# A change to a kernel

A Trainium2 kernel in Tile for eight cores. Each change is traced through the code before it is run; then its result is given, and at the end why.

## The inputs

From the reference program:

~~~python
kernel_name = 'mk_macaron_d1_jaxref_r4_ecf8da'
~~~

The reference program's inputs, by name, type and shape, before any split over the cores:

~~~text
L0_attn_x: bfloat16 [2, 1024, 512]
L0_attn_w_q: bfloat16 [512, 512]
L0_attn_w_k: bfloat16 [512, 512]
L0_attn_w_v: bfloat16 [512, 512]
L0_attn_w_o: bfloat16 [512, 512]
L0_ffn_weight: bfloat16 [512, 512]
L0_ffn_bias: bfloat16 [512]
L0_ffn_ln_gamma: bfloat16 [512]
L0_ffn_ln_beta: bfloat16 [512]
~~~

## The kernel

This version passes the check below. Parts that the changes do not touch are left out, as marked.

~~~python
import numpy as np
import ml_dtypes
import concourse.bass as bass
import concourse.tile as tile
from concourse import mybir
from concourse.libnrt import ArmIdentity
from concourse.kernels.custom_comms.operand import get_peer_info
BF = mybir.dt.bfloat16
F32 = mybir.dt.float32
I16 = mybir.dt.int16
I32 = mybir.dt.int32
AF = mybir.ActivationFunctionType
AL = mybir.AluOpType
AX = mybir.AxisListType
ET = mybir.EngineType
SHIFT = 35.0
L_LO = 1e-25
L_HI = 1e33
LN_EPS = 1e-5
EPS_LL = 1e-10 / (1.0 + 1e-5)
HALF_LL = 0.5 * (1.0 + 1e-5) ** -0.5
SLOT = (0, 2, 1, 3)
SCALE = float(1.0 / np.sqrt(32.0))
def input_shard_spec():
    heads = (("core_b", "hbm"), None)
    return {
        "L0_attn_x": ("core_a", None, None),
        "L0_attn_w_q": heads,
        "L0_attn_w_k": heads,
        "L0_attn_w_v": heads,
    }
def _constants():
    ident = np.eye(128, dtype=np.float32)
# ... lines 34 to 43 left out
    cos = np.tile(np.cos(emb).T, (4, 1))
    sin = np.tile(np.sin(emb).T, (4, 1))
# ... lines 46 to 50 left out
_BY = {}
# ... lines 52 to 54 left out
def _peer(arm, r):
    dst = _BY[arm.logical - arm.logical % 8 + r].pa
    return get_peer_info(arm.pa, dst)
def kernel(tc, ins, outs):
# ... lines 59 to 64 left out
    with (
        tc.sbuf_pool(name="cpool", bufs=1) as cp,
        tc.sbuf_pool(name="wpool", bufs=1) as wp,
        tc.sbuf_pool(name="stat", bufs=4) as sp,
        tc.sbuf_pool(name="work", bufs=3) as wk,
        tc.sbuf_pool(name="probs", bufs=4) as pb,
        tc.psum_pool(name="psum", bufs=2) as pp,
    ):
        gat = [cp.tile([128, 4, 4, 128], BF, name=f"gat{t}") for t in range(2)]
        PW = [128, 64, 64]
        crecv = [cp.tile([128, 4, PW[p]], BF, name=f"crecv{p}") for p in range(3)]
        yrecv = [cp.tile([PW[p], 8, 512], BF, name=f"yrecv{p}") for p in range(3)]
        frecv = cp.tile([1, 8, 16], F32, name="frecv")
        crecv_x = cp.tile([128, 4, 256], BF, name="crecv_x")
        yrecv_x = cp.tile([128, 8, 2, 512], BF, name="yrecv_x")
        pid = nc.sync.partition_id()
        with tc.collective(
            replica_groups=[list(range(8))],
            shared_outs=[b[:] for b in (*gat, *crecv, *yrecv, frecv, crecv_x, yrecv_x)],
            sems=16,
        ) as cc:
            g_sem, c_sem, y_sem = cc.sems[0:2], cc.sems[2:5], (cc.sems[5:7], cc.sems[7:9], cc.sems[9:11])
            f_sem, cx_sem, yx_sem, g2_sem = cc.sems[11], cc.sems[12], cc.sems[13:15], cc.sems[15]
            def group_send(jobs, with_flag=False):
                total, ftotal = {}, set()
                for arm in tc.SwitchCoreId([ET.Pool], n=128):
                    me = arm.logical % 8
                    g, j = me // 4 * 4, me % 4
                    order = (j ^ 2, j ^ 3, j ^ 1, j) if SLOT[j] < 2 else (j ^ 1, j, j ^ 2, j ^ 3)
                    for k, (dst_of, src_of, recvs) in enumerate(jobs):
                        for r in order:
                            info = _peer(arm, g + r)
                            sem = next(sem for sem, senders, _ in recvs if j in senders)
                            cc.remote_dma(
                                dst_of(j), src_of(r), remote_sem=sem,
                                pid=info.peer_pid, routing_id=info.peer_routing_id,
                                dma_engine_mask=info.peer_dma_mask,
                            )
                        for q, (_, senders, _) in enumerate(recvs):
                            inc = sum(
                                bin(_peer(_BY[arm.logical - me + g + x], me).peer_dma_mask).count("1") for x in senders
                            )
                            total.setdefault((k, q), set()).add(inc)
                    if with_flag:
                        finc = 0
                        for r in range(8):
                            info = _peer(arm, r)
                            cc.remote_dma(
                                frecv[:, me, :], flag[:], remote_sem=f_sem, pid=info.peer_pid,
                                routing_id=info.peer_routing_id, dma_engine_mask=info.peer_dma_mask,
                            )
                            finc += bin(_peer(_BY[arm.logical - me + r], me).peer_dma_mask).count("1")
                        ftotal.add(finc)
                for k, (_, _, recvs) in enumerate(jobs):
                    for q, (sem, _, bufs) in enumerate(recvs):
                        assert len(total[k, q]) == 1, total
                        cc.wait_inc(sem, total[k, q].pop(), acquire=bufs, expected_ns=2200)
                if with_flag:
                    assert len(ftotal) == 1, ftotal
                    cc.wait_inc(f_sem, ftotal.pop(), acquire=[frecv[:]], expected_ns=2200)
            region = tc.manual_schedule(engines={ET.PE, ET.Activation, ET.DVE})
            region.__enter__()
            wf = wp.tile([128, 4, 512], BF, name="wf")
            wv_ = ins["L0_ffn_weight"].rearrange("(o p) f -> p o f", p=128)
            cst = cp.tile([128, 256], BF, name="cst")
# ... lines 130 to 133 left out
            xs = cp.tile([128, 2, 512], BF, name="xs")
            j = pid % 4
            nc.sync.dma_start(out=xs[:, 0, :], in_=x_d[bass.ds((j % 2) * 256 + (j // 2) * 128, 128), :])
            nc.sync.dma_start(out=xs[0:64, 1, :], in_=x_d[bass.ds(j * 64 + 512, 64), :])
            nc.sync.dma_start(out=xs[64:128, 1, :], in_=x_d[bass.ds(j * 64 + 768, 64), :])
            gb = cp.tile([8, 128], BF, name="gb")
            nc.sync.dma_start(out=gb[0:4, :], in_=ins["L0_ffn_ln_gamma"].rearrange("(a p) -> a p", p=128))
            nc.sync.dma_start(out=gb[4:8, :], in_=ins["L0_ffn_ln_beta"].rearrange("(a p) -> a p", p=128))
            brow0 = cp.tile([1, 512], BF, name="brow0")
            nc.sync.dma_start(out=brow0[:], in_=ins["L0_ffn_bias"].rearrange("(a p) -> a p", a=1))
            wqkv = wp.tile([128, 3, 512], BF, name="wqkv")
            for i, n in enumerate(("L0_attn_w_k", "L0_attn_w_q", "L0_attn_w_v")):
                nc.sync.dma_start(out=wqkv[:, i, :], in_=ins[n][:, :])
            trig = cp.tile([128, 2, 1024], F32, name="trig")
            tv = trig_d[:, :].rearrange("p (a t) -> p a t", a=2)
            for c in range(2):
                nc.sync.dma_start(out=trig[:, :, 512 * c : 512 * c + 512], in_=tv[:, :, 512 * c : 512 * c + 512])
            wo = wp.tile([128, 4, 512], BF, name="wo")
            nc.sync.dma_start(out=wo[:], in_=ins["L0_attn_w_o"].rearrange("(o p) f -> p o f", p=128))
            ident = cst[:, 0:128]
            rot = cst[:, 128:256]
            ones_f = cp.tile([128, 128], F32, name="ones_f")
            nc.vector.memset(ones_f[:], 1.0)
            ones_b = cp.tile([128, 128], BF, name="ones_b")
            nc.vector.memset(ones_b[:], 1.0)
            warm = cp.tile([128, 512], BF, name="warm_rhs")
            nc.vector.memset(warm[:], 0.0)
            eps_ll = cp.tile([128, 1], F32, name="eps_ll")
            nc.vector.memset(eps_ll[:], EPS_LL)
            eps_ln = cp.tile([128, 1], F32, name="eps_ln")
            nc.vector.memset(eps_ln[:], LN_EPS)
            nshift = cp.tile([128, 1], F32, name="nshift")
            nc.vector.memset(nshift[:], -SHIFT)
            mrow = cp.tile([128, 2, 128], BF, name="mrow")
# ... lines 168 to 170 left out
            vaug = cp.tile([128, 8, 4, 33], BF, name="vaug")
            nc.gpsimd.memset(vaug[:, :, :, 32:33], 1.0)
            def moments(src):
                n = src.shape[0]
                st = sp.tile([n, 6], F32, name="st", tag=f"st{n}")
                mv = sp.tile([n, 2], F32, name="mv", tag=f"mv{n}")
                nc.vector.bn_stats(st[:], src)
                nc.vector.bn_aggr(mv[:], st[:])
                return mv
            def rstd(mv, eps):
                n = mv.shape[0]
                rs = sp.tile([n, 1], F32, name="rs", tag=f"rs{n}")
                lnv = sp.tile([n, 1], F32, name="lnv", tag=f"lnv{n}")
                nc.scalar.activation(lnv[:], mv[:, 1:2], AF.Ln, bias=eps[0:n])
                nc.scalar.activation(rs[:], lnv[:], AF.Exp, scale=-0.5)
                return rs
            def ln_stats(src, eps):
                mv = moments(src)
                return mv, rstd(mv, eps)
            def dummy(n, where=None):
                if where is None:
                    where = pp.tile([128, 512], F32, name="warm", tag="big")[:]
                for _ in range(n):
                    nc.tensor.matmul(where, ones_b[:], warm[:], start=True, stop=True)
            def normed(src, mv, rs, tag):
                n = src.shape[0]
                xn = wk.tile([n, 512], BF, name="xn", tag=f"{tag}{n}", bufs=2)
                nc.vector.tensor_scalar(
                    out=xn[:], in0=src, scalar1=mv[:, 0:1], scalar2=rs[:], op0=AL.subtract, op1=AL.mult
                )
                return xn
            def transposed(xn, tag="m"):
                n = xn.shape[0]
                ps = pp.tile([128, 4, n], BF, name="t_ps", tag=tag)
                for ft in range(4):
                    nc.tensor.transpose(ps[:, ft, :], xn[:, ft * 128 : ft * 128 + 128], ident[0:n, 0:n])
                return ps
            def parts(xn, split, tag="m"):
                n = xn.shape[0]
                out = []
                for a, b in ((0, split), (split, 4)):
                    ps = pp.tile([128, b - a, n], BF, name="t_ps", tag=tag)
                    for ft in range(a, b):
                        nc.tensor.transpose(ps[:, ft - a, :], xn[:, ft * 128 : ft * 128 + 128], ident[0:n, 0:n])
                    out.append(ps)
                return out
            def normed_parts(src, mv, rs, split, tag):
                n = src.shape[0]
                xn = wk.tile([n, 512], BF, name="xn", tag=f"{tag}{n}", bufs=2)
                for c in (slice(0, 128 * split), slice(128 * split, 512)):
                    nc.vector.tensor_scalar(
                        out=xn[:, c], in0=src[:, c], scalar1=mv[:, 0:1], scalar2=rs[:], op0=AL.subtract, op1=AL.mult
                    )
                return xn
            brow = cp.tile([1, 512], BF, name="brow")
            nc.gpsimd.tensor_scalar(out=brow[:], in0=brow0[:], scalar1=0.5, scalar2=None, op0=AL.mult)
            asum = cp.tile([128, 3], F32, name="asum")
            junk = [wk.tile([128, 1024], BF, name=f"junk{i}", tag=f"junk{i}", bufs=1) for i in range(2)]
            wt_ps = []
            def w_transposes(os_):
                for o in os_:
                    for ft in range(4):
                        nc.tensor.transpose(
                            wt_ps[ft // 2][:, ft % 2, o * 128 : o * 128 + 128],
                            wf[:, o, ft * 128 : ft * 128 + 128], ident,
                        )
            def xt_evac(xt_ps):
                xt = wk.tile([128, 4, 128], BF, name="xt", tag="xt", bufs=2)
                for ft in range(4):
                    nc.scalar.activation(
                        xt[:, ft, :], xt_ps[:, ft, :], AF.Identity, scale=gcol[:, ft : ft + 1],
                        bias=gcol[:, 4 + ft : 5 + ft],
                    )
                return xt
            def ffn1(t, xt):
                for ft in range(4):
                    nc.tensor.matmul(ys[t][:], xt[:, ft, :], wt[:, ft, :], start=False, stop=(ft == 3))
            wti = wp.tile([128, 4, 512], I16, name="wti")
            wt = wp.tile([128, 4, 512], BF, name="wt")
            wT = wp.tile([128, 3, 4, 128], BF, name="wT")
            wR = wp.tile([128, 2, 4, 128], BF, name="wR")
            x1 = cp.tile([128, 2, 512], BF, name="x1")
            xn2t = [cp.tile([128, 4, 128], BF, name=f"xn2t{t}") for t in range(2)]
            g_job = [
                (lambda s: gat[0][:, SLOT[s]], lambda r: xn2t[0][:],
                 [(g_sem[0], (0, 2), [gat[0][:, 0:2]]), (g2_sem, (1, 3), [gat[0][:, 2:4]])]),
                (lambda s: gat[1][:, s], lambda r: xn2t[1][:], [(g_sem[1], range(4), [gat[1][:]])]),
            ]
            def rotated(i):
                src = wT[:, i].rearrange("p f (h a k) -> p (f h) a k", a=2, k=16)
                dst = wR[:, i].rearrange("p f (h a k) -> p (f h) a k", a=2, k=16)
                nc.vector.tensor_scalar(
                    out=dst[:, :, 0, :], in0=src[:, :, 1, :], scalar1=-1.0, scalar2=None, op0=AL.mult
                )
                nc.vector.tensor_copy(dst[:, :, 1, :], src[:, :, 0, :])
            ys = [pp.tile([128, 512], F32, name="y", tag="o") for _ in range(2)]
            spare = ys[1][:]
            dummy(7, spare)
            wt_ps += [pp.tile([128, 2, 512], BF, name="wt_ps", tag="big") for _ in range(2)]
            nc.scalar.activation(
# ... lines 271 to 278 left out
            tot = pp.tile([128, 4], F32, name="tot", tag="m")
            nc.tensor.matmul(tot[:, 0:3], ones_f[:], asum[:], start=True, stop=True)
            w_transposes((2, 3))
            winv = cp.tile([128, 3], F32, name="winv")
# ... lines 283 to 288 left out
            gb_ps = pp.tile([128, 8], BF, name="gb_ps", tag="m")
            nc.tensor.transpose(gb_ps[:], gb[:], cst[0:8, 0:8])
            nc.tensor.matmul(ys[0][:], ident, xs[:, 0, :], start=True, stop=False)
            gcol = cp.tile([128, 8], F32, name="gcol")
# ... lines 293 to 305 left out
            def clip(ft):
                nc.vector.tensor_scalar(
                    out=wt[:, ft, :], in0=wti[:, ft, :], scalar1=-1.0, scalar2=1.0, op0=AL.max, op1=AL.min
                )
            xt = wk.tile([128, 4, 128], BF, name="xt", tag="xt", bufs=2)
# ... lines 311 to 317 left out
            for ft in range(2, 4):
                nc.vector.tensor_scalar(
                    out=xt[:, ft, :], in0=xt_ps[1][:, ft - 2, :], scalar1=gcol[:, ft : ft + 1],
                    scalar2=gcol[:, 4 + ft : 5 + ft], op0=AL.mult, op1=AL.add,
                )
            clip(2)
            clip(3)
            dummy(1, spare)
            for ft in range(4):
                nc.tensor.matmul(ys[0][:], xt[:, ft, :], wt[:, ft, :], start=False, stop=(ft == 3))
            w_ps = [transposed(wqkv[:, i, :], "big") for i in range(2)]
            mv1 = moments(xs[:, 1, :])
            rs1 = rstd(mv1, eps_ll)
            mv2 = moments(ys[0][:])
            xn = normed(xs[:, 1, :], mv1, rs1, "xn")
            nc.scalar.copy(wT[:, 0], w_ps[0][:])
            rs2 = rstd(mv2, eps_ln)
            xn2 = normed_parts(ys[0][:], mv2, rs2, 3, "xn2")
            xt_ps = transposed(xn, "big")
            xt = wk.tile([128, 4, 128], BF, name="xt", tag="xt", bufs=2)
            def xt_part(fts):
                for ft in fts:
                    nc.scalar.activation(
                        xt[:, ft, :], xt_ps[:, ft, :], AF.Identity, scale=gcol[:, ft : ft + 1],
                        bias=gcol[:, 4 + ft : 5 + ft],
                    )
            xt_part((0, 1))
            dummy(2, spare)
            xt2_ps = parts(xn2, 3)
            nc.scalar.copy(xn2t[0][:, 0:3, :], xt2_ps[0][:])
            xt_part((2, 3))
            nc.vector.tensor_copy(xn2t[0][:, 3:4, :], xt2_ps[1][:])
            group_send(g_job[0:1])
            nc.tensor.matmul(ys[1][:], ident, xs[:, 1, :], start=True, stop=False)
            nc.tensor.matmul(ys[1][:], ones_b[0:1, :], brow[:], start=False, stop=False)
            ffn1(1, xt)
            w_psv = transposed(wqkv[:, 2, :], "m")
            nc.vector.tensor_copy(wT[:, 1], w_ps[1][:])
            rotated(0)
            nc.scalar.copy(wT[:, 2], w_psv[:])
            nc.scalar.copy(x1[:, 0, :], ys[0][:])
            woT = wp.tile([128, 4, 512], BF, name="woT")
            woC = wp.tile([128, 4, 512], BF, name="woC")
            x1C = cp.tile([128, 512], BF, name="x1C")
            wtg = wp.tile([128, 4, 512], BF, name="wtg")
            bcol = cp.tile([128, 4, 64], BF, name="bcol")
            nc.gpsimd.tensor_copy(
                bcol[:], gcol[:, 4:8].rearrange("p (a b) -> p a b", b=1).to_broadcast([128, 4, 64])
            )
            zb = cp.tile([64, 512], F32, name="zb")
            def prep_wo(half):
                w_ps = pp.tile([128, 2, 512], BF, name="wo_ps", tag="m")
                for o in range(4):
                    for f in range(2):
                        ft = 2 * half + f
                        nc.tensor.transpose(
                            w_ps[:, f, o * 128 : o * 128 + 128], wo[:, o, ft * 128 : ft * 128 + 128], ident
                        )
                cm_ps = pp.tile([128, 2], F32, name="cm_ps", tag="m")
                for f in range(2):
                    ft = 2 * half + f
                    for o in range(4):
                        nc.tensor.matmul(
                            cm_ps[:, f : f + 1], wo[:, o, ft * 128 : ft * 128 + 128], ones_b[:, 0:1],
                            start=(o == 0), stop=(o == 3),
                        )
                nc.vector.tensor_copy(woT[:, 2 * half : 2 * half + 2, :], w_ps[:])
                cm = sp.tile([128, 2], F32, name="cm")
                nc.vector.tensor_scalar(out=cm[:], in0=cm_ps[:], scalar1=1.0 / 512, scalar2=None, op0=AL.mult)
                return half, cm
            def centre_wo(state):
                half, cm = state
                for f in range(2):
                    ft = 2 * half + f
                    nc.vector.tensor_scalar(
                        out=woC[:, ft, :], in0=woT[:, ft, :], scalar1=cm[:, f : f + 1], scalar2=None, op0=AL.subtract
                    )
            def centre_x1():
                mv = moments(x1[:, 1, :])
                nc.vector.tensor_scalar(
                    out=x1C[:], in0=x1[:, 1, :], scalar1=mv[:, 0:1], scalar2=None, op0=AL.subtract
                )
            def prep_weight():
                for ft in range(4):
                    nc.vector.tensor_scalar(
                        out=wtg[:, ft, :], in0=wt[:, ft, :], scalar1=gcol[:, ft : ft + 1], scalar2=None, op0=AL.mult
                    )
            def prep_bias(z_ps, fts):
                if z_ps is None:
                    z_ps = pp.tile([64, 512], F32, name="z_ps", tag="m")
                    nc.tensor.matmul(z_ps[:], ones_b[0:1, 0:64], brow[:], start=True, stop=False)
                for ft in fts:
                    nc.tensor.matmul(z_ps[:], bcol[:, ft, :], wt[:, ft, :], start=False, stop=(ft == 3))
                if 3 in fts:
                    nc.vector.tensor_copy(zb[:], z_ps[:])
                return z_ps
            rotated(1)
            mv3 = moments(ys[1][:])
            rs3 = rstd(mv3, eps_ln)
            nmr = sp.tile([128, 1], F32, name="nmr")
            nc.vector.tensor_scalar(
                out=nmr[:], in0=mv3[:, 0:1], scalar1=rs3[:], scalar2=-1.0, op0=AL.mult, op1=AL.mult
            )
            xn2b = wk.tile([128, 512], BF, name="xn", tag="xn2128", bufs=2)
            nc.scalar.activation(xn2b[:], ys[1][:], AF.Identity, scale=rs3[:], bias=nmr[:])
            def send_tile1():
                xt2_ps = transposed(xn2b, "o")
                nc.scalar.copy(xn2t[1][:], xt2_ps[:])
                nc.scalar.copy(x1[:, 1, :], ys[1][:])
                group_send(g_job[1:2])
            qk = [cp.tile([128, 1024], BF, name="kT"), cp.tile([128, 1024], BF, name="qT")]
            kT, qT = qk
            pend = {}
            def proj(which, g):
                ps = pp.tile([128, 2, 256], F32, name="pj", tag="m" if g else "big")
                for a, w in enumerate((wT,) if g else (wT, wR)):
                    for ft in range(4):
                        if g < 2:
                            tok = gat[0][:, 2 * g : 2 * g + 2, ft, :]
                        else:
                            tok = gat[1][:, :, ft, 64 * (g - 2) : 64 * (g - 2) + 64]
                        nc.tensor.matmul(ps[:, a, :], w[:, which, ft, :], tok, start=(ft == 0), stop=(ft == 3))
                if g:
                    sb = wk.tile([128, 256], BF, name="pj_sb", tag="pj_sb")
                    if g == 1:
                        nc.scalar.copy(sb[:], ps[:, 0, :])
                    else:
                        nc.vector.tensor_copy(sb[:], ps[:, 0, :])
                    pend[which, g] = (ps, sb)
                else:
                    pend[which, g] = (ps, None)
            def rope(which, g):
                ps, sb = pend.pop((which, g))
                cs = slice(256 * g, 256 * g + 256)
                if sb is not None:
                    nc.tensor.matmul(ps[:, 1, :], rot, sb[:], start=True, stop=True)
                tmp = wk.tile([128, 2, 256], F32, name="tmp", tag="tmp")
                nc.vector.tensor_tensor(out=tmp[:], in0=ps[:, 0:2, :], in1=trig[:, :, cs], op=AL.mult)
                eng = nc.gpsimd if which == 0 else nc.vector
                eng.tensor_tensor(out=qk[which][:, cs], in0=tmp[:, 0, :], in1=tmp[:, 1, :], op=AL.add)
            def vproj(g, n=2):
                ps = pp.tile([128, 4, 128], F32, name="vps", tag="o" if g < 2 else "m")
                for k in range(n):
                    for ft in range(4):
                        if g < 2:
                            nc.tensor.matmul(
                                ps[:, k, :], gat[0][:, 2 * g + k, ft, :], wT[:, 2, ft, :],
                                start=(ft == 0), stop=(ft == 3),
                            )
                            continue
                        for b in range(2):
                            nc.tensor.matmul(
                                ps[64 * b : 64 * b + 64, k, :],
                                gat[1][:, 2 * k + b, ft, 64 * (g - 2) : 64 * (g - 2) + 64],
                                wT[:, 2, ft, :], start=(ft == 0), stop=(ft == 3),
                            )
                eng = nc.scalar.copy if g < 2 else nc.vector.tensor_copy
                eng(vaug[:, 2 * g : 2 * g + n, :, 0:32], ps[:, 0:n, :].rearrange("p k (h d) -> p k h d", h=4))
            PIECES = [[(0, 1), (2, 3)], [(4, 5)], [(6, 7)]]
            ctxT = [cp.tile([128, 256 * len(g)], BF, name=f"ctxT{p}") for p, g in enumerate(PIECES)]
            CHUNKS = {
# ... lines 479 to 481 left out
            UNITS = [(grp, kts, pair) for grp in CHUNKS for kts in CHUNKS[grp] for pair in range(2)]
            o_tiles = {}
            probs = {}
            def scores(i):
                grp, kts, pair = UNITS[i]
                s_ps = pp.tile([128, 2, 512], F32, name="s_ps", tag="big")
# ... lines 488 to 513 left out
                pt = pb.tile([128, 2, 512], BF, name="pt", tag="pt")
                nc.scalar.activation(pt[:, :, 0:col], s_ps[:, :, 0:col], AF.Exp, bias=nshift[:], scale=SCALE)
                probs[i] = (pt, segs)
            def open_bank(grp):
                if grp not in o_tiles:
                    bank = pp.tile([128, 512], F32, name="o_ps", tag="o")
                    o_tiles[grp] = [bank[:, 0:264].rearrange("p (a h d) -> p a h d", a=2, h=4), 0, bank]
            def weigh(i):
# ... lines 522 to 526 left out
                for kt, q, c0 in segs:
                    for hh in range(2):
# ... lines 529 to 534 left out
                        o_tiles[grp][1] += 1
            def keep_warm(grp, n):
                open_bank(grp)
                for _ in range(n):
                    nc.tensor.matmul(
                        o_tiles[grp][2][:, 264:512], ones_b[:], warm[:, 0:248], start=o_tiles[grp][1] == 0,
                        stop=o_tiles[grp][1] == 0,
                    )
            def to_ctx(cq, dst, split=1):
                n = cq.shape[1]
                c_ps = pp.tile([128, n, 128], BF, name="c_ps", tag="m")
                for i in range(n):
                    nc.tensor.transpose(c_ps[:, i, :], cq[:, i, :], ident)
                if split == 2:
                    nc.vector.tensor_copy(dst, c_ps[:, 0, :].rearrange("p (a t) -> p a t", a=2))
                else:
                    nc.vector.tensor_copy(dst.rearrange("p (n t) -> p n t", n=n), c_ps[:])
            eq = cp.tile([128, 4, 8], BF, name="eq")
            flag = cp.tile([1, 16], F32, name="flag")
            def normalise(k):
                grp = (2 * k, 2 * k + 1)
                o_ps = o_tiles[grp][0]
                ls = o_ps[:, :, :, 32:33]
                lc = sp.tile([128, 2, 4, 1], F32, name="lc", tag="lc")
                nc.vector.tensor_scalar(out=lc[:], in0=ls, scalar1=L_HI, scalar2=L_LO, op0=AL.min, op1=AL.max)
                rl = sp.tile([128, 2, 4, 1], F32, name="rl", tag="rl")
                nc.vector.reciprocal(rl[:], lc[:])
                cq = wk.tile([128, 2, 4, 32], BF, name="cq", tag="cq")
                nc.vector.tensor_tensor(
                    out=cq[:], in0=o_ps[:, :, :, 0:32], in1=rl[:].to_broadcast([128, 2, 4, 32]), op=AL.mult
                )
                nc.vector.tensor_tensor(
                    out=eq[:, k].rearrange("p (a b c) -> p a b c", a=2, c=1), in0=lc[:], in1=ls, op=AL.is_equal
                )
                pend["n", k] = cq
            def context(k):
                cq = pend.pop(("n", k))
                p = max(k - 1, 0)
                to_ctx(
                    cq[:].rearrange("p a h d -> p a (h d)"),
                    ctxT[p][:, 256 * (k % 2) : 256 * (k % 2) + 256] if p == 0 else ctxT[p][:],
                )
            def exact():
                ctx_x = cp.tile([128, 4, 256], BF, name="ctx_x")
                for q in range(8):
                    cqs = wk.tile([128, 1, 128], BF, name="cqs", tag="cqs", bufs=2)
                    nk = 128 * (q + 1)
                    qc = slice(128 * q, 128 * q + 128)
                    for h in range(4):
                        hp = slice(32 * h, 32 * h + 32)
                        s2 = pp.tile([128, 1024], F32, name="s2", tag="big")
# ... lines 586 to 588 left out
                        mx = sp.tile([128, 3], F32, name="mx", tag="mx", bufs=2)
# ... lines 590 to 595 left out
                        dg = wk.tile([128, 128], BF, name="dg", tag="dg", bufs=2)
# ... lines 597 to 599 left out
                        st = pp.tile([128, 1024], F32, name="sT", tag="big")
# ... lines 601 to 606 left out
                        pt = pb.tile([128, 1024], BF, name="ptx", tag="pt")
                        nc.scalar.activation(pt[:, 0:nk], st[:, 0:nk], AF.Exp, scale=SCALE)
                        o2 = pp.tile([128, 33], F32, name="o2", tag="m")
# ... lines 610 to 614 left out
                        r2 = sp.tile([128, 1], F32, name="r2", tag="r2", bufs=2)
# ... lines 616 to 621 left out
                    else:
                        r, col = 2 * (q % 2), 128 + 64 * (q // 2 - 2)
                        to_ctx(cqs[:], ctx_x[:, r : r + 2, col : col + 64], split=2)
                return ctx_x
            def piece_job(p):
                w = PW[p]
                def mine(r):
                    r = r if p else SLOT[r]
                    return ctxT[p][:, r * w : r * w + w]
                return (lambda s: crecv[p][:, s, :], mine, [(c_sem[p], range(4), [crecv[p][:]])])
            def project(cr, sel, t, part, o=None):
                n = cr.shape[2]
                if part == 0:
                    o = pp.tile([n, 512], F32, name="op", tag="m")
                    nc.tensor.matmul(o[:], sel, x1[:, t, :], start=True, stop=False)
                for s in ((0,), (1, 2, 3))[part]:
                    nc.tensor.matmul(o[:], cr[:, s, :], woT[:, s, :], start=False, stop=(s == 3))
                return o
            def tail_norm(o):
                n = o.shape[0]
                x2 = wk.tile([n, 512], BF, name="x2", tag=f"x2{n}", bufs=2)
                mv, rs = ln_stats(o[:], eps_ll)
                nc.vector.tensor_copy(x2[:], o[:])
                return x2, normed(x2[:], mv, rs, "xn")
            def tail_in(state):
                x2, xn = state
                n = x2.shape[0]
                y = pp.tile([n, 512], F32, name="y2", tag="o")
                nc.tensor.matmul(y[:], ones_b[0:1, 0:n], brow[:], start=True, stop=False)
                xt_ps = transposed(xn)
                xt = wk.tile([128, 4, n], BF, name="xt", tag=f"xt{n}", bufs=2)
                for ft in range(4):
                    gained(nc.vector, xt, xt_ps, ft)
                return x2, y, xt
            def gained(eng, xt, xt_ps, ft, base=0):
                if eng is nc.scalar:
                    nc.scalar.activation(
                        xt[:, ft, :], xt_ps[:, ft - base, :], AF.Identity, scale=gcol[:, ft : ft + 1],
                        bias=gcol[:, 4 + ft : 5 + ft],
                    )
                else:
                    eng.tensor_scalar(
                        out=xt[:, ft, :], in0=xt_ps[:, ft - base, :], scalar1=gcol[:, ft : ft + 1],
                        scalar2=gcol[:, 4 + ft : 5 + ft], op0=AL.mult, op1=AL.add,
                    )
            def tail_mm(state, fts):
                x2, y, xt = state
                for ft in fts:
                    nc.tensor.matmul(y[:], xt[:, ft, :], wt[:, ft, :], start=False, stop=(ft == 3))
            def tail_out(state):
                x2, y, xt = state
                n = x2.shape[0]
                yo = wk.tile([n, 512], BF, name="yo", tag=f"yo{n}", bufs=2)
                nc.vector.tensor_tensor(out=yo[:], in0=y[:], in1=x2[:], op=AL.add)
                return yo
            def project_of(p, part, o=None):
                return project(crecv[p], ident if p == 0 else cst[:, 64 * (p - 1) : 64 * p], min(p, 1), part, o)
            def centred(p):
                xT = wk.tile([128, 4, 64], BF, name="xT", tag="xT", bufs=2)
                sq = wk.tile([128, 4, 64], BF, name="sq", tag="sq", bufs=2)
                sel = cst[:, 64 * (p - 1) : 64 * p]
                x_ps = []
                for hf in range(2):
                    ps = pp.tile([128, 2, 64], F32, name="x_ps", tag="big")
                    for f in range(2):
                        cs = slice(128 * (2 * hf + f), 128 * (2 * hf + f) + 128)
                        nc.tensor.matmul(ps[:, f, :], x1C[:, cs], sel, start=True, stop=False)
                        for r in range(4):
                            nc.tensor.matmul(ps[:, f, :], woC[:, r, cs], crecv[p][:, r, :], start=False, stop=(r == 3))
                    x_ps.append(ps)
                for k in range(2):
                    nc.scalar.activation(sq[:, 2 * k : 2 * k + 2, :], x_ps[k][:], AF.Square)
                    nc.vector.tensor_copy(xT[:, 2 - 2 * k : 4 - 2 * k, :], x_ps[1 - k][:])
                return xT, sq
            def row_scale(sq):
                v_ps = pp.tile([64, 1], F32, name="v_ps", tag="o")
                for ft in range(4):
                    nc.tensor.matmul(v_ps[:], sq[:, ft, :], ones_b[:, 0:1], start=(ft == 0), stop=(ft == 3))
                lnv = sp.tile([64, 1], F32, name="lnv", tag="lnv64")
                rs = sp.tile([64, 1], F32, name="rs", tag="rs64")
                nc.scalar.activation(lnv[:], v_ps[:], AF.Ln, scale=1.0 / 512, bias=eps_ll[0:64])
                nc.scalar.activation(rs[:], lnv[:], AF.Exp, scale=-0.5)
                return rs
            def ffn2(xT, rs, o):
                z = wk.tile([64, 512], F32, name="z", tag="z", bufs=2)
                nc.vector.tensor_tensor(out=z[:], in0=o[:], in1=zb[:], op=AL.add)
                yo = wk.tile([64, 512], BF, name="yo", tag="yo64", bufs=2)
                y = [pp.tile([64, 256], F32, name="y2", tag="o") for _ in range(2)]
# ... lines 710 to 716 left out
                return yo
            def send_out(p, yo):
                for arm in tc.SwitchCoreId([ET.Pool, ET.SP], n=128):
                    me = arm.logical % 8
                    info = _peer(arm, 0)
                    slot = me if p else me // 4 * 4 + SLOT[me % 4]
                    if me:
                        cc.remote_dma(
                            yrecv[p][:, slot, :], yo[:], remote_sem=y_sem[p][me // 4], pid=info.peer_pid,
                            routing_id=info.peer_routing_id, dma_engine_mask=info.peer_dma_mask,
                        )
                    else:
                        t0 = (0, 512, 768)[p]
                        nc.sync.dma_start(out=out_d[0, t0 : t0 + PW[p], :], in_=yo[:])
            def store_out(p, batches=(0, 1)):
                w = PW[p]
                t0 = (0, 512, 768)[p]
                for arm in tc.SwitchCoreId([ET.Pool, ET.SP], n=128):
                    if arm.logical % 8:
                        continue
                    for b in batches:
                        lo = 1 - b
                        inc = sum(
                            bin(_peer(_BY[arm.logical + 4 * b + r], 0).peer_dma_mask).count("1")
                            for r in range(lo, 4)
                        )
                        got = yrecv[p][:, 4 * b + lo : 4 * b + 4, :]
                        cc.wait_inc(y_sem[p][b], inc, acquire=[got])
                        nc.sync.dma_start(
                            out=out_d[b, t0 + lo * w : t0 + 4 * w, :].rearrange("(j p) f -> p j f", p=w), in_=got
                        )
            H = {}
            fill = {
                0: lambda: H.update(w0=prep_wo(0)),
                1: lambda: (proj(0, 2), proj(1, 2)),
                2: lambda: (normalise(0), rope(0, 2), rope(1, 2)),
                3: lambda: (vproj(2), centre_wo(H["w0"])),
                4: lambda: (context(0), proj(0, 3)),
                5: lambda: (proj(1, 3), normalise(1)),
                6: lambda: (rope(0, 3), rope(1, 3)),
                7: lambda: (context(1), group_send([piece_job(0)])),
                8: lambda: vproj(3),
                9: lambda: (H.update(w1=prep_wo(1)), centre_wo(H["w1"])),
                10: lambda: H.update(a=project_of(0, 0)),
                11: lambda: (project_of(0, 1, H["a"]), normalise(2), H.update(a=tail_norm(H["a"]))),
                12: lambda: (context(2), group_send([piece_job(1)])),
                13: lambda: H.update(a=tail_in(H["a"])),
                14: lambda: (tail_mm(H["a"], (0, 1)), centre_x1()),
                15: lambda: (tail_mm(H["a"], (2, 3)), send_out(0, tail_out(H["a"])), store_out(0, (0,))),
                16: lambda: (keep_warm((6, 7), 2), prep_weight()),
                17: lambda: keep_warm((6, 7), 2),
                18: lambda: keep_warm((6, 7), 1),
            }
            proj(0, 0)
            proj(1, 0)
            rope(0, 0)
            rope(1, 0)
            proj(0, 1)
            proj(1, 1)
            send_tile1()
            scores(0)
# ... lines 778 to 793 left out
            cnt = pp.tile([1, 32], F32, name="cnt", tag="o")
            nc.tensor.matmul(cnt[:], ones_b[:, 0:1], eq[:].rearrange("p a b -> p (a b)"), start=True, stop=True)
            bad = sp.tile([1, 1], F32, name="bad")
# ... lines 797 to 806 left out
            anybad = sp.tile([1, 1], F32, name="anybad")
# ... lines 808 to 810 left out
            flag_i = sp.tile([1, 1], I32, name="flag_i")
            nc.vector.tensor_copy(flag_i[:], anybad[:])
            oC = project_of(2, 0)
            project_of(2, 1, oC)
            rsC = row_scale(sqC)
            send_out(2, ffn2(xC, rsC, oC))
            store_out(2)
            v = nc.values_load(flag_i[:])
            with tc.If(v > 0):
                ctx_x = exact()
                group_send([(lambda s: crecv_x[:, s, :], lambda r: ctx_x[:, r, :], [(cx_sem, range(4), [crecv_x[:]])])])
                y_x = cp.tile([128, 2, 512], BF, name="y_x")
                for t in range(2):
                    cr = crecv_x[:, :, 128 * t : 128 * t + 128]
                    o = project(cr, ident, t, 0)
                    project(cr, ident, t, 1, o)
                    st = tail_in(tail_norm(o))
                    tail_mm(st, range(4))
                    yt = tail_out(st)
                    nc.vector.tensor_copy(y_x[:, t, :], yt[:])
                for arm in tc.SwitchCoreId([ET.Pool, ET.SP], n=128):
                    me = arm.logical % 8
                    info = _peer(arm, 0)
                    cc.remote_dma(
                        yrecv_x[:, me], y_x[:], remote_sem=yx_sem[me // 4], pid=info.peer_pid,
                        routing_id=info.peer_routing_id, dma_engine_mask=info.peer_dma_mask,
                    )
                    if me == 0:
                        for b in range(2):
# ... lines 840 to 843 left out
                            got = yrecv_x[:, 4 * b : 4 * b + 4]
                            cc.wait_inc(yx_sem[b], inc, acquire=[got])
                            for r in range(4):
                                t0 = 128 * SLOT[r]
# ... lines 848 to 855 left out
~~~

## The check

Each version is built for the chip and then run in the instruction-level simulator with its race detector on. The run must end, and the outputs must be finite and agree with the reference within bounds. A version can fail by a data race, a semaphore race, a deadlock, NaN or inf, wrong values, a read of memory that it has not written, or a refusal by the build. The simulator fills memory that was never written with NaN and refuses most reads of bytes that still belong to an earlier tile. Tile gives a tile its slot at its first write; tiles of one tag take their slots in the order in which the code first writes them, while other ready work may be reordered; a deadlock over slots is found when the kernel is built.

## Change 1, to the kernel above

~~~diff
--- before.py
+++ after.py
@@ -70,7 +70,7 @@
         tc.sbuf_pool(name="probs", bufs=4) as pb,
         tc.psum_pool(name="psum", bufs=2) as pp,
     ):
-        gat = [cp.tile([128, 4, 4, 128], BF, name=f"gat{t}") for t in range(2)]
+        gat = [cp.tile([128, 4, 4, 128], BF, name="gat0"), cp.tile([128, 2, 4, 4, 64], BF, name="gat1")]
         PW = [128, 64, 64]
         crecv = [cp.tile([128, 4, PW[p]], BF, name=f"crecv{p}") for p in range(3)]
         yrecv = [cp.tile([PW[p], 8, 512], BF, name=f"yrecv{p}") for p in range(3)]
@@ -81,10 +81,10 @@
         with tc.collective(
             replica_groups=[list(range(8))],
             shared_outs=[b[:] for b in (*gat, *crecv, *yrecv, frecv, crecv_x, yrecv_x)],
-            sems=16,
+            sems=17,
         ) as cc:
             g_sem, c_sem, y_sem = cc.sems[0:2], cc.sems[2:5], (cc.sems[5:7], cc.sems[7:9], cc.sems[9:11])
-            f_sem, cx_sem, yx_sem, g2_sem = cc.sems[11], cc.sems[12], cc.sems[13:15], cc.sems[15]
+            f_sem, cx_sem, yx_sem, g2_sem, g3_sem = cc.sems[11], cc.sems[12], cc.sems[13:15], cc.sems[15], cc.sems[16]
             def group_send(jobs, with_flag=False):
                 total, ftotal = {}, set()
                 for arm in tc.SwitchCoreId([ET.Pool], n=128):
@@ -146,10 +146,10 @@
                 nc.sync.dma_start(out=wqkv[:, i, :], in_=ins[n][:, :])
             trig = cp.tile([128, 2, 1024], F32, name="trig")
             tv = trig_d[:, :].rearrange("p (a t) -> p a t", a=2)
-            for c in range(2):
-                nc.sync.dma_start(out=trig[:, :, 512 * c : 512 * c + 512], in_=tv[:, :, 512 * c : 512 * c + 512])
             wo = wp.tile([128, 4, 512], BF, name="wo")
+            nc.sync.dma_start(out=trig[:, :, 0:512], in_=tv[:, :, 0:512])
             nc.sync.dma_start(out=wo[:], in_=ins["L0_attn_w_o"].rearrange("(o p) f -> p o f", p=128))
+            nc.sync.dma_start(out=trig[:, :, 512:1024], in_=tv[:, :, 512:1024])
             ident = cst[:, 0:128]
             rot = cst[:, 128:256]
             ones_f = cp.tile([128, 128], F32, name="ones_f")
@@ -250,11 +250,12 @@
             wT = wp.tile([128, 3, 4, 128], BF, name="wT")
             wR = wp.tile([128, 2, 4, 128], BF, name="wR")
             x1 = cp.tile([128, 2, 512], BF, name="x1")
-            xn2t = [cp.tile([128, 4, 128], BF, name=f"xn2t{t}") for t in range(2)]
+            xn2t = [cp.tile([128, 4, 128], BF, name="xn2t0"), cp.tile([128, 2, 4, 64], BF, name="xn2t1")]
             g_job = [
                 (lambda s: gat[0][:, SLOT[s]], lambda r: xn2t[0][:],
                  [(g_sem[0], (0, 2), [gat[0][:, 0:2]]), (g2_sem, (1, 3), [gat[0][:, 2:4]])]),
-                (lambda s: gat[1][:, s], lambda r: xn2t[1][:], [(g_sem[1], range(4), [gat[1][:]])]),
+                (lambda s: gat[1][:, 0, s], lambda r: xn2t[1][:, 0], [(g_sem[1], range(4), [gat[1][:, 0]])]),
+                (lambda s: gat[1][:, 1, s], lambda r: xn2t[1][:, 1], [(g3_sem, range(4), [gat[1][:, 1]])]),
             ]
             def rotated(i):
                 src = wT[:, i].rearrange("p f (h a k) -> p (f h) a k", a=2, k=16)
@@ -326,36 +327,6 @@
             for ft in range(4):
                 nc.tensor.matmul(ys[0][:], xt[:, ft, :], wt[:, ft, :], start=False, stop=(ft == 3))
             w_ps = [transposed(wqkv[:, i, :], "big") for i in range(2)]
-            mv1 = moments(xs[:, 1, :])
-            rs1 = rstd(mv1, eps_ll)
-            mv2 = moments(ys[0][:])
-            xn = normed(xs[:, 1, :], mv1, rs1, "xn")
-            nc.scalar.copy(wT[:, 0], w_ps[0][:])
-            rs2 = rstd(mv2, eps_ln)
-            xn2 = normed_parts(ys[0][:], mv2, rs2, 3, "xn2")
-            xt_ps = transposed(xn, "big")
-            xt = wk.tile([128, 4, 128], BF, name="xt", tag="xt", bufs=2)
-            def xt_part(fts):
-                for ft in fts:
-                    nc.scalar.activation(
-                        xt[:, ft, :], xt_ps[:, ft, :], AF.Identity, scale=gcol[:, ft : ft + 1],
-                        bias=gcol[:, 4 + ft : 5 + ft],
-                    )
-            xt_part((0, 1))
-            dummy(2, spare)
-            xt2_ps = parts(xn2, 3)
-            nc.scalar.copy(xn2t[0][:, 0:3, :], xt2_ps[0][:])
-            xt_part((2, 3))
-            nc.vector.tensor_copy(xn2t[0][:, 3:4, :], xt2_ps[1][:])
-            group_send(g_job[0:1])
-            nc.tensor.matmul(ys[1][:], ident, xs[:, 1, :], start=True, stop=False)
-            nc.tensor.matmul(ys[1][:], ones_b[0:1, :], brow[:], start=False, stop=False)
-            ffn1(1, xt)
-            w_psv = transposed(wqkv[:, 2, :], "m")
-            nc.vector.tensor_copy(wT[:, 1], w_ps[1][:])
-            rotated(0)
-            nc.scalar.copy(wT[:, 2], w_psv[:])
-            nc.scalar.copy(x1[:, 0, :], ys[0][:])
             woT = wp.tile([128, 4, 512], BF, name="woT")
             woC = wp.tile([128, 4, 512], BF, name="woC")
             x1C = cp.tile([128, 512], BF, name="x1C")
@@ -381,10 +352,44 @@
                             cm_ps[:, f : f + 1], wo[:, o, ft * 128 : ft * 128 + 128], ones_b[:, 0:1],
                             start=(o == 0), stop=(o == 3),
                         )
+                return half, w_ps, cm_ps
+            def evac_wo(state):
+                half, w_ps, cm_ps = state
                 nc.vector.tensor_copy(woT[:, 2 * half : 2 * half + 2, :], w_ps[:])
                 cm = sp.tile([128, 2], F32, name="cm")
                 nc.vector.tensor_scalar(out=cm[:], in0=cm_ps[:], scalar1=1.0 / 512, scalar2=None, op0=AL.mult)
                 return half, cm
+            mv1 = moments(xs[:, 1, :])
+            rs1 = rstd(mv1, eps_ll)
+            mv2 = moments(ys[0][:])
+            xn = normed(xs[:, 1, :], mv1, rs1, "xn")
+            nc.scalar.copy(wT[:, 0], w_ps[0][:])
+            rs2 = rstd(mv2, eps_ln)
+            xn2 = normed_parts(ys[0][:], mv2, rs2, 3, "xn2")
+            xt_ps = transposed(xn, "big")
+            xt = wk.tile([128, 4, 128], BF, name="xt", tag="xt", bufs=2)
+            def xt_part(fts):
+                for ft in fts:
+                    nc.scalar.activation(
+                        xt[:, ft, :], xt_ps[:, ft, :], AF.Identity, scale=gcol[:, ft : ft + 1],
+                        bias=gcol[:, 4 + ft : 5 + ft],
+                    )
+            xt_part((0, 1))
+            dummy(2, spare)
+            xt2_ps = parts(xn2, 3)
+            nc.scalar.copy(xn2t[0][:, 0:3, :], xt2_ps[0][:])
+            xt_part((2, 3))
+            nc.vector.tensor_copy(xn2t[0][:, 3:4, :], xt2_ps[1][:])
+            group_send(g_job[0:1])
+            nc.tensor.matmul(ys[1][:], ident, xs[:, 1, :], start=True, stop=False)
+            nc.tensor.matmul(ys[1][:], ones_b[0:1, :], brow[:], start=False, stop=False)
+            w0 = prep_wo(0)
+            ffn1(1, xt)
+            w_psv = transposed(wqkv[:, 2, :], "m")
+            nc.vector.tensor_copy(wT[:, 1], w_ps[1][:])
+            rotated(0)
+            nc.scalar.copy(wT[:, 2], w_psv[:])
+            nc.scalar.copy(x1[:, 0, :], ys[0][:])
             def centre_wo(state):
                 half, cm = state
                 for f in range(2):
@@ -412,6 +417,7 @@
                     nc.vector.tensor_copy(zb[:], z_ps[:])
                 return z_ps
             rotated(1)
+            w0 = evac_wo(w0)
             mv3 = moments(ys[1][:])
             rs3 = rstd(mv3, eps_ln)
             nmr = sp.tile([128, 1], F32, name="nmr")
@@ -422,9 +428,10 @@
             nc.scalar.activation(xn2b[:], ys[1][:], AF.Identity, scale=rs3[:], bias=nmr[:])
             def send_tile1():
                 xt2_ps = transposed(xn2b, "o")
-                nc.scalar.copy(xn2t[1][:], xt2_ps[:])
+                for k in range(2):
+                    nc.scalar.copy(xn2t[1][:, k], xt2_ps[:, :, 64 * k : 64 * k + 64])
                 nc.scalar.copy(x1[:, 1, :], ys[1][:])
-                group_send(g_job[1:2])
+                group_send(g_job[1:3])
             qk = [cp.tile([128, 1024], BF, name="kT"), cp.tile([128, 1024], BF, name="qT")]
             kT, qT = qk
             pend = {}
@@ -435,7 +442,7 @@
                         if g < 2:
                             tok = gat[0][:, 2 * g : 2 * g + 2, ft, :]
                         else:
-                            tok = gat[1][:, :, ft, 64 * (g - 2) : 64 * (g - 2) + 64]
+                            tok = gat[1][:, g - 2, :, ft, :]
                         nc.tensor.matmul(ps[:, a, :], w[:, which, ft, :], tok, start=(ft == 0), stop=(ft == 3))
                 if g:
                     sb = wk.tile([128, 256], BF, name="pj_sb", tag="pj_sb")
@@ -468,7 +475,7 @@
                         for b in range(2):
                             nc.tensor.matmul(
                                 ps[64 * b : 64 * b + 64, k, :],
-                                gat[1][:, 2 * k + b, ft, 64 * (g - 2) : 64 * (g - 2) + 64],
+                                gat[1][:, g - 2, 2 * k + b, ft, :],
                                 wT[:, 2, ft, :], start=(ft == 0), stop=(ft == 3),
                             )
                 eng = nc.scalar.copy if g < 2 else nc.vector.tensor_copy
@@ -633,15 +640,15 @@
                 n = cr.shape[2]
                 if part == 0:
                     o = pp.tile([n, 512], F32, name="op", tag="m")
-                    nc.tensor.matmul(o[:], sel, x1[:, t, :], start=True, stop=False)
-                for s in ((0,), (1, 2, 3))[part]:
-                    nc.tensor.matmul(o[:], cr[:, s, :], woT[:, s, :], start=False, stop=(s == 3))
+                    if sel is not None:
+                        nc.tensor.matmul(o[:], sel, x1[:, t, :], start=True, stop=False)
+                for s in ((0, 1), (2, 3))[part] if sel is None else ((0,), (1, 2, 3))[part]:
+                    nc.tensor.matmul(o[:], cr[:, s, :], woT[:, s, :], start=sel is None and s == 0, stop=(s == 3))
                 return o
-            def tail_norm(o):
-                n = o.shape[0]
-                x2 = wk.tile([n, 512], BF, name="x2", tag=f"x2{n}", bufs=2)
-                mv, rs = ln_stats(o[:], eps_ll)
-                nc.vector.tensor_copy(x2[:], o[:])
+            def tail_norm(o, t):
+                x2 = wk.tile([128, 512], BF, name="x2", tag="x2", bufs=2)
+                nc.vector.tensor_tensor(out=x2[:], in0=o[:], in1=x1[:, t, :], op=AL.add)
+                mv, rs = ln_stats(x2[:], eps_ll)
                 return x2, normed(x2[:], mv, rs, "xn")
             def tail_in(state):
                 x2, xn = state
@@ -675,7 +682,7 @@
                 nc.vector.tensor_tensor(out=yo[:], in0=y[:], in1=x2[:], op=AL.add)
                 return yo
             def project_of(p, part, o=None):
-                return project(crecv[p], ident if p == 0 else cst[:, 64 * (p - 1) : 64 * p], min(p, 1), part, o)
+                return project(crecv[p], None if p == 0 else cst[:, 64 * (p - 1) : 64 * p], min(p, 1), part, o)
             def centred(p):
                 xT = wk.tile([128, 4, 64], BF, name="xT", tag="xT", bufs=2)
                 sq = wk.tile([128, 4, 64], BF, name="sq", tag="sq", bufs=2)
@@ -747,22 +754,24 @@
                         )
             H = {}
             fill = {
-                0: lambda: H.update(w0=prep_wo(0)),
-                1: lambda: (proj(0, 2), proj(1, 2)),
-                2: lambda: (normalise(0), rope(0, 2), rope(1, 2)),
-                3: lambda: (vproj(2), centre_wo(H["w0"])),
-                4: lambda: (context(0), proj(0, 3)),
-                5: lambda: (proj(1, 3), normalise(1)),
-                6: lambda: (rope(0, 3), rope(1, 3)),
-                7: lambda: (context(1), group_send([piece_job(0)])),
-                8: lambda: vproj(3),
-                9: lambda: (H.update(w1=prep_wo(1)), centre_wo(H["w1"])),
+                0: lambda: (proj(0, 2), proj(1, 2), centre_wo(w0)),
+                1: lambda: (rope(0, 2), rope(1, 2)),
+                2: lambda: (normalise(0), proj(0, 3)),
+                3: lambda: (context(0), proj(1, 3)),
+                4: lambda: (rope(0, 3), rope(1, 3)),
+                5: lambda: (vproj(2), normalise(1)),
+                6: lambda: H.update(w1=prep_wo(1)),
+                7: lambda: (context(1), group_send([piece_job(0)]), H.update(w1=evac_wo(H["w1"]))),
+                8: lambda: (vproj(3), centre_wo(H["w1"])),
+                9: lambda: keep_warm((4, 5), 2),
                 10: lambda: H.update(a=project_of(0, 0)),
-                11: lambda: (project_of(0, 1, H["a"]), normalise(2), H.update(a=tail_norm(H["a"]))),
-                12: lambda: (context(2), group_send([piece_job(1)])),
-                13: lambda: H.update(a=tail_in(H["a"])),
-                14: lambda: (tail_mm(H["a"], (0, 1)), centre_x1()),
-                15: lambda: (tail_mm(H["a"], (2, 3)), send_out(0, tail_out(H["a"])), store_out(0, (0,))),
+                11: lambda: (project_of(0, 1, H["a"]), H.update(a=tail_norm(H["a"], 0)), normalise(2)),
+                12: lambda: keep_warm((6, 7), 2),
+                13: lambda: (H.update(a=tail_in(H["a"])), context(2), group_send([piece_job(1)])),
+                14: lambda: tail_mm(H["a"], (0, 1)),
+                15: lambda: (
+                    tail_mm(H["a"], (2, 3)), send_out(0, tail_out(H["a"])), store_out(0, (0,)), centre_x1(),
+                ),
                 16: lambda: (keep_warm((6, 7), 2), prep_weight()),
                 17: lambda: keep_warm((6, 7), 2),
                 18: lambda: keep_warm((6, 7), 1),
@@ -822,9 +831,9 @@
                 y_x = cp.tile([128, 2, 512], BF, name="y_x")
                 for t in range(2):
                     cr = crecv_x[:, :, 128 * t : 128 * t + 128]
-                    o = project(cr, ident, t, 0)
-                    project(cr, ident, t, 1, o)
-                    st = tail_in(tail_norm(o))
+                    o = project(cr, None, t, 0)
+                    project(cr, None, t, 1, o)
+                    st = tail_in(tail_norm(o, t))
                     tail_mm(st, range(4))
                     yt = tail_out(st)
                     nc.vector.tensor_copy(y_x[:, t, :], yt[:])
~~~

### Trace

1. The hunks, in order.
- `gat[1]` becomes `[128, 2, 4, 4, 64]`, with the same bytes.
- `sems=17`; `g3_sem = cc.sems[16]` is new.
- The two `trig` loads now stand around the `wo` load.
- `xn2t[1]` becomes `[128, 2, 4, 64]`; the tile-1 job splits in two, on `g_sem[1]` and `g3_sem`.
- The tile-0 block moves below `prep_wo`. `prep_wo` loses its evacuation, which becomes `evac_wo`. `w0 = prep_wo(0)` stands before `ffn1(1, xt)`, and `w0 = evac_wo(w0)` after `rotated(1)`. PSUM tag "m".
- `send_tile1` makes two copies and sends two jobs; `proj` and `vproj` index the new `gat[1]`.
- `project` accepts `sel is None`; `tail_norm(o, t)` adds `x1` on DVE; the callers follow.
- The `fill` table is rearranged. Tags "m" and "o".
- The exact branch passes `None` and `t`.

2. Layout of `gat[1]`. The sender writes `gat[1][:, k, s]`, shape `[128, 4, 64]`, from `xn2t[1][:, k]`, shape `[128, 4, 64]`. The source is `xt2_ps[:, :, 64 * k : 64 * k + 64]`, also `[128, 4, 64]`. `proj` with g=2 reads `gat[1][:, 0, :, ft, :]`, which is 4 senders by 64 tokens = 256 columns, the width of `ps[:, a, :]`. With g=3 it reads half 1. `vproj` reads `gat[1][:, g - 2, 2 * k + b, ft, :]`: 64 columns of weights into 64 output partitions. These are the same tokens that the old slice `64 * (g - 2)` selected. Layout closes.

3. Semaphores. Each job in `group_send` computes its increment under the key `(k, q)`. Job 0 waits `g_sem[1]` for `gat[1][:, 0]`, and job 1 waits `g3_sem` for `gat[1][:, 1]`. Index 16 was not in use: indices 0 to 15 were handed out, with `g2_sem` at 15. No two jobs share a semaphore, so no wait can be met by the other job's bytes. Any limit on the builder's `sems` is not visible in the printed lines.

4. The `trig` loads fill disjoint column ranges and are read only through the tile `trig`; `wo` is loaded before any PE read, by Tile's tracked dependence. Closes.

5. Tag "m" around `prep_wo(0)`. The pool is `bufs=2`. "big" holds 4 KiB tiles (`s_ps`, 2 banks each), so it takes 4 banks; "o" takes 2 and "m" takes 2. That is all 8 banks of 2 KiB the Trainium skill's PSUM page gives per partition, so "m" has exactly two slots. `parts(xn2, 3)` uses both and both are evacuated before. `prep_wo(0)` then takes both, as `w_ps` and `cm_ps`. `w_psv = transposed(wqkv[:, 2, :], "m")` is first written while both are held. Can PE wait here for ever?

The release needs `evac_wo(w0)` on DVE. Before it on DVE stand `tensor_copy(wT[:, 1], w_ps[1][:])`, `rotated(0)` and `rotated(1)`. These read `wT[:, 0]`, copied by ACT earlier, `w_ps[1]` of tag "big", written by PE earlier, and `wT[:, 1]`, which the first of them writes. None of them reads `w_psv`. `mv3`, which needs `ffn1`, comes after the evacuation, and `ffn1` is ahead of `w_psv` on PE. So DVE reaches `evac_wo`, a slot frees, and `w_psv` proceeds. This wait ends.

6. Fills 0 to 5, tag "m". `proj(0, 2)` and `proj(1, 2)` take both slots in fill 0; the two ropes of fill 1 read and free them. Fill 2 gives `proj(0, 3)` one slot. Fill 3: `context(0)` takes the other, and its DVE copy of `c_ps` frees it; `proj(1, 3)` takes that slot. Is the DVE copy behind anything that needs `proj(1, 3)`? No: the copy precedes the `sb` copy of `proj(1, 3)` in the text. Fill 4's ropes free both. Fill 5: `vproj(2)` takes one slot, and its own `nc.vector.tensor_copy` into `vaug` frees it. Both slots are free after fill 5.

7. Fill 6: `H.update(w1=prep_wo(1))`. PE writes `w_ps` (first "m" slot) and `cm_ps` (second "m" slot). `prep_wo` now ends with `return half, w_ps, cm_ps`, so nothing in fill 6 reads either tile. Their only readers are the two DVE instructions of `evac_wo`: the copy into `woT` and the scaling into `cm`.

8. Fill 7: `(context(1), group_send([piece_job(0)]), H.update(w1=evac_wo(H["w1"])))`. A Python tuple evaluates left to right, so `context(1)` is written first. It calls `to_ctx`, which has `c_ps = pp.tile([128, n, 128], BF, name="c_ps", tag="m")`, two PE transposes into it, and `nc.vector.tensor_copy(dst..., c_ps[:])`. Only afterwards come the DVE instructions of `evac_wo`. Which event frees a slot for `c_ps`?
- The transposes into `c_ps` need an "m" slot. The two holders are `w_ps` and `cm_ps` of `prep_wo(1)`.
- Each holder is freed only after its DVE read in `evac_wo`.
- On DVE those reads stand behind the `tensor_copy` of `c_ps`.
- That `tensor_copy` waits for the transposes into `c_ps`.

Could DVE run `evac_wo` first? `region = tc.manual_schedule(engines={ET.PE, ET.Activation, ET.DVE})` is entered before all of this and names DVE and PE, so their order is the written one. The Trainium skill also says the VectorE queue is strict FIFO, so a waiting copy blocks what follows it. Could `c_ps` take its slot before `cm_ps`? No: tiles of one tag are first written in text order, and fill 6 precedes fill 7. The loop that walks `fill` is left out, but whichever units lie between, the table's numbering puts key 6 before key 7. The cycle stands.

9. Contrast with step 5: there the instruction needing the third slot fed an ACT copy, and DVE reached the evacuation freely. Here the third tile's own reader is on DVE ahead of the evacuation. In the version before, `prep_wo` evacuated inside itself, so both slots were free when anything followed.

10. The rest. `project` with `sel is None` sets `start=True` at s=0 in part 0, over s=(0, 1) and then (2, 3), with `stop` at 3; sound. `tail_norm` adds PSUM `o` to SBUF `x1[:, t, :]`, one PSUM input on DVE, which is legal. In fills 9 and 12 `keep_warm` writes to "o" banks; `normalise(1)` and `normalise(2)` have come before, and `y2` takes the other "o" slot. Fill 13 runs `tail_in` and `context(2)`, each with one short-lived "m" tile. No further fault.

11. Forecast. The data layout, semaphores and accumulation flags hold. The certain fault is at fills 6 and 7: two "m" slots held by `prep_wo(1)`, a third "m" tile whose DVE reader precedes the `evac_wo` that would free one. It does not depend on timing, and slot deadlocks are found when the kernel is built, so it should be met before any run. The remaining doubt is the unprinted loop and how strictly the manual region fixes the DVE order.

Verdict before the run: it deadlocks (chance of passing: 8 in 100).

### Result

The version deadlocked.

~~~text
concourse.bass_interp.DeadlockException: Deadlock detected!
Tile c_ps_2250 (needed by I-2251, InstMatmult from kernel.py::554) is waiting for a slot of tag 'm' of pool 'psum' (bufs=2); all of that tag's slots are held by cm_ps_2226, wo_ps_2217.
If the tiles on a line above must be live at the same time, raise bufs= for their tag or give some of them another tag.
Core 0, ins I-2252, InstMatmult from kernel.py::554 deadlocked waiting for instruction I-2251, InstMatmult from kernel.py::554 to start in instruction I-2252
Core 0, ins I-2253, InstTensorCopy from kernel.py::558 deadlocked waiting for instruction I-2252, InstMatmult from kernel.py::554 to complete in instruction I-2253
Core 0, ins I-2253, InstTensorCopy from kernel.py::558 deadlocked waiting for instruction I-2251, InstMatmult from kernel.py::554 to complete in instruction I-2253
Core 0, ins I-2254, BassTileSwitchBlock from kernel.py::90 deadlocked waiting for instruction I-2253, InstTensorCopy from kernel.py::558 to complete in instruction I-2254
Core 0, ins I-2767, InstRemoteWaitInc from kernel.py::121 deadlocked waiting for instruction I-2294, InstRemoteDMAHostgenTriggerAnt from kernel.py::98 to start in instruction I-2767
Core 0, ins I-2767, InstRemoteWaitInc from kernel.py::121 deadlocked waiting for instruction I-2722, InstRemoteDMAHostgenTriggerAnt from kernel.py::98 to start in instruction I-2767
Core 0, ins I-2767, InstRemoteWai
~~~

## Trying a fix

Step 8 found it: c_ps_2250 is the tile of context(1), waiting for a slot of tag 'm' while wo_ps_2217 and cm_ps_2226 of prep_wo(1) hold both. Fill 7 set it off; evac_wo must precede context(1) there. The message's end is cut.

~~~diff
--- before.py
+++ after.py
@@ -762,5 +762,5 @@
                 5: lambda: (vproj(2), normalise(1)),
                 6: lambda: H.update(w1=prep_wo(1)),
-                7: lambda: (context(1), group_send([piece_job(0)]), H.update(w1=evac_wo(H["w1"]))),
+                7: lambda: (H.update(w1=evac_wo(H["w1"])), context(1), group_send([piece_job(0)])),
                 8: lambda: (vproj(3), centre_wo(H["w1"])),
                 9: lambda: keep_warm((4, 5), 2),
~~~

Both reads in evac_wo depend only on the matmuls and transposes of fill 6, so DVE frees the two slots before it reaches the copy of c_ps. No tile or byte is added, and centre_wo in fill 8 still follows. The other printed fills pair their "m" tiles with earlier readers. The risk is a second fault hidden behind this one: vproj(2) now comes only in fill 5, keep_warm runs earlier, and the unit loop is not printed. Chance of passing: 85 in 100.

The patched version passed the check.

The run confirms that reading `w_ps` and `cm_ps` before `c_ps` ends the slot cycle, and it showed no second fault; the patched version was not run on a chip. The patch cures the fault. It gives up the postponement of `evac_wo` past `context(1)` and the send of piece 0. "`evac_wo` must precede `context(1)` there" is too strict: it is enough that one of the two reads in `evac_wo` stands before the copy of `c_ps`, and `prep_wo(1)` with its evacuation could also be written wholly after `context(1)`. Neither was run.

## Why change 1 failed

The deciding rule is that tag "m" has two slots, each freed only after its tile's last reader, and that `tc.manual_schedule` keeps the DVE order as written. The two slots and the engines of the region are printed in the code; that the order is kept is inferred, and the message and the patched run fit it. While both slots are held by tiles whose last readers are on DVE, at least one of those readers must therefore stand ahead of the reader of a third tile of the tag, if that one is on DVE too. Before the change `prep_wo` did its own evacuation and `prep_wo(1)` stood in fill 9, so its tiles held no slot when `context(1)`, in fill 7, asked for one.

On a chip. The build stops while the instructions are being ordered, so no program exists and nothing reaches a chip.

The trace in hindsight. The deciding steps are 7 and 8, and they hold. The contrast that step 9 draws with step 5 holds too: there DVE reaches `evac_wo(w0)` without needing `w_psv`, and the patched version keeps that early split. Step 9 puts its last clause too strongly: in the version before, the slots need not have been free already, but their readers were written ahead of any later tile's. Step 8 assumed that the left-out loop walks the fills in key order; the message fits that. Step 10 named no second fault, and the run of the patched version met none. The doubt about how strictly the manual region fixes the DVE order is settled for this pair: no order that freed a slot was found.

To carry over. When a helper's evacuation is split off from the PE writes that fill a two-slot PSUM tag, check whether both slots stay held until the postponed evacuation. If they do, that evacuation must not wait for a later tile of the tag, whether because that tile's reader is written ahead of it on the same in-order engine or through a chain over other engines.
